# A change to a kernel

A Trainium2 kernel in raw Bass. Each change is traced through the code before it is run; then its result is given, and at the end why.

## The inputs

From the reference program:

~~~python
kernel_name = 'mk_decoder_preln_d4_seqx_r8_0f6668'
~~~

The reference program's inputs, by name, type and shape:

~~~text
x: float32 [64, 64, 128]
ctx_1024: float32 [64, 64, 128]
L0_attn_Wq: float32 [128, 128]
L0_attn_Wk: float32 [128, 128]
L0_attn_Wv: float32 [128, 128]
L0_attn_Wo: float32 [128, 128]
L0_attn_lq1: float32 [8]
L0_attn_lk1: float32 [8]
L0_attn_lq2: float32 [8]
L0_attn_lk2: float32 [8]
L0_attn_ln_g: float32 [16]
L0_attn_ln_b: float32 [16]
L0_ffn_q_node_w: float32 [15, 128]
L0_ffn_q_node_b: float32 [15]
L0_ffn_q_w1: float32 [16, 128, 64]
L0_ffn_q_b1: float32 [16, 64]
L0_ffn_q_w2: float32 [16, 64, 128]
L0_ffn_q_b2: float32 [16, 128]
L0_ffn_k_node_w: float32 [15, 128]
L0_ffn_k_node_b: float32 [15]
L0_ffn_k_w1: float32 [16, 128, 64]
L0_ffn_k_b1: float32 [16, 64]
L0_ffn_k_w2: float32 [16, 64, 128]
L0_ffn_k_b2: float32 [16, 128]
L0_ffn_v_node_w: float32 [15, 128]
L0_ffn_v_node_b: float32 [15]
L0_ffn_v_w1: float32 [16, 128, 64]
L0_ffn_v_b1: float32 [16, 64]
L0_ffn_v_w2: float32 [16, 64, 128]
L0_ffn_v_b2: float32 [16, 128]
L1_attn_Wqkv: float32 [128, 384]
L1_attn_bqkv: float32 [384]
L1_attn_Wout: float32 [128, 128]
L1_attn_bout: float32 [128]
L1_xattn_q_w: float32 [128, 128]
L1_xattn_k_w: float32 [128, 128]
L1_xattn_norm_w: float32 [128]
L1_xattn_gate_w: float32 [128, 128]
L1_xattn_gate_b: float32 [128]
L1_ffn_gate_w: float32 [128, 8]
L1_ffn_gate_b: float32 [8]
L1_ffn_sh_w1: float32 [128, 512]
L1_ffn_sh_b1: float32 [512]
L1_ffn_sh_w2: float32 [512, 128]
L1_ffn_sh_b2: float32 [128]
L1_ffn_ew1: float32 [8, 128, 512]
L1_ffn_eb1: float32 [8, 512]
L1_ffn_ew2: float32 [8, 512, 128]
L1_ffn_eb2: float32 [8, 128]
L2_attn_attention_mask: int32 [4, 512]
L2_attn_Wq: float32 [128, 128]
L2_attn_bq: float32 [128]
L2_attn_Wqa: float32 [128, 128]
L2_attn_bqa: float32 [128]
L2_attn_Wk: float32 [128, 128]
L2_attn_bk: float32 [128]
L2_attn_Wka: float32 [128, 128]
L2_attn_bka: float32 [128]
L2_attn_Wv: float32 [128, 128]
L2_attn_bv: float32 [128]
L2_attn_gamma: float32 [128]
L2_attn_beta: float32 [128]
L2_xattn_wq: float32 [128, 128]
L2_xattn_bq: float32 [128]
L2_xattn_wk: float32 [128, 128]
L2_xattn_bk: float32 [128]
L2_xattn_wv: float32 [128, 128]
L2_xattn_bv: float32 [128]
L2_xattn_wo: float32 [128, 128]
L2_xattn_bo: float32 [128]
L2_ffn_W1: float32 [512, 128]
L2_ffn_b1: float32 [512]
L2_ffn_W2: float32 [128, 512]
L2_ffn_b2: float32 [128]
L3_attn_Wq: float32 [128, 128]
L3_attn_bq: float32 [128]
L3_attn_Wk: float32 [128, 128]
L3_attn_bk: float32 [128]
L3_attn_Wv: float32 [128, 128]
L3_attn_bv: float32 [128]
L3_attn_Wo: float32 [128, 128]
L3_attn_bo: float32 [128]
L3_attn_gamma: float32 [128]
L3_attn_beta: float32 [128]
L3_attn_rel_bias: float32 [16, 32, 32]
L3_xattn_wq: float32 [4, 32, 32]
L3_xattn_wk: float32 [4, 32, 32]
L3_xattn_wv: float32 [4, 32, 32]
L3_xattn_bq: float32 [128]
L3_xattn_bk: float32 [128]
L3_xattn_bv: float32 [128]
L3_ffn_wr: float32 [8, 128]
L3_ffn_w1: float32 [8, 128, 512]
L3_ffn_b1: float32 [8, 512]
L3_ffn_w2: float32 [8, 512, 128]
L3_ffn_b2: float32 [8, 128]
~~~

## The kernel

This version passes the check below. Parts that the changes do not touch are left out, as marked.

~~~python
from contextlib import ExitStack
import concourse.bass as bass
from concourse import mybir
F32 = mybir.dt.float32
BF16 = mybir.dt.bfloat16
ALU = mybir.AluOpType
ACT = mybir.ActivationFunctionType
AX = mybir.AxisListType
P = 128
NB, SL = 64, 64
NT = NB * SL // P
GT = 4
NG = NT // GT
GN = GT * P
NH = 16
# ... lines 16 to 24 left out
ROWS = ["a1_bv", "a1_bo", "x1_gb", "x1_nw", "a2_bq", "a2_bk", "a2_bv", "a2_bqa", "a2_bka",
# ... lines 26 to 28 left out
        self.sem, self.per = sem, per
    def after(self, g, k=None):
        return g * self.per + (self.per if k is None else k)
class Chain:
    def __init__(self, sem, per):
        self.sem, self.per, self.k, self.base = sem, per, 0, 0
    def link(self, eng, ins, g=0):
# ... lines 36 to 44 left out
        self.sem, self.k, self.dyn = sem, 0, 0
    def link(self, eng, ins, g=None):
# ... lines 47 to 54 left out
def pipeline(eng, body, links=None, per=0):
# ... lines 56 to 65 left out
def flat(ap):
    return ap.rearrange("p a b -> p (a b)")
def bc(ap, axis, shape):
    return ap.unsqueeze(axis).to_broadcast(shape)
class Phase:
    def __init__(self, nc, tag):
        self.nc, self.tag, self.ctx, self.sems = nc, tag, ExitStack(), []
    def sb(self, name, shape, dt=F32):
        return self.ctx.enter_context(self.nc.sbuf_tensor(f"{self.tag}_{name}", shape, dt))
    def ps(self, name, shape, dt=F32):
        return self.ctx.enter_context(self.nc.psum_tensor(f"{self.tag}_{name}", shape, dt))
    def counter(self, name, per=1):
        s = self.nc.alloc_semaphore(f"{self.tag}_{name}")
        self.sems.append(s)
        return Signal(s, per)
# ... lines 81 to 94 left out
    def __init__(self, ph, tag="ln", width=1, out=None):
# ... lines 96 to 102 left out
        self.xn_ready = ph.counter(f"{tag}_xn_ready")
    def stats_part(self, v, chain, g, src, eps=LN_EPS):
# ... lines 105 to 147 left out
    ph = Phase(nc, "load")
# ... lines 149 to 156 left out
            sp.dma_start(k.rows[:, :, :], d["rows"].rearrange("p (r n) -> p r n", n=P)).then_inc(loaded.sem, 16)
# ... lines 158 to 161 left out
            act.dma_start(k.ident[:, :], d["ident"]).then_inc(made.sem, 16)
# ... lines 163 to 170 left out
def attention(nc, k, d, tag, q, kk, vv, o=None, kv="self", width=8, qb=None, kb=None, vb=None,
              ob=None, affine=None, bias=False, restricted=False, diff=None, fill=None):
    ph = Phase(nc, tag)
    W1 = width + 1
    cross = kv == "ctx"
    NS = NT
    stats = ph.sb("stats", [P, GT, 6])
# ... lines 178 to 188 stand in the diff
    mx = ph.sb("mx", [P, 2, NH])
# ... lines 190 to 195 left out
    S = ph.ps("S", [P, 2, 2, 512])
    TP = ph.ps("TP", [P, 2, 512])
    AV = ph.ps("AV", [P, 512])
    PJ = ph.ps("PJ", [P, 512])
# ... lines 200 to 210 stand in the diff
    v_product, v_ready = ph.counter("v_product"), ph.counter("v_ready")
    scores, shifted, weights = ph.counter("scores"), ph.counter("shifted"), ph.counter("weights", 2)
    em_ready = ph.counter("em_ready")
    turned, pT_half = ph.counter("turned", 2), ph.counter("pT_half", 2)
    values, values_taken = ph.counter("values"), ph.counter("values_taken")
    att_ready = ph.counter("att_ready")
    att_turned, attT_ready, projected = ph.counter("att_turned"), ph.counter("attT_ready"), ph.counter("projected")
# ... lines 218 to 232 left out
    if bias:
        relT = ph.sb("relT", [32, NH, 32])
        mt = ph.sb("mt", [32, 192])
        u = ph.sb("u", [32, NH, SL])
# ... lines 237 to 242 stand in the diff
    block = nc.Block()
    with block:
        @block.sync
        def _(sp):
            sp.dma_start(mask8[:, :], d["mask8"]).then_inc(setup_in.sem, 16)
            if diff:
                sp.dma_start(lq[:, :, :], d["lq"].rearrange("p (a b) -> p a b", b=8)).then_inc(setup_in.sem, 16)
            if bias:
                sp.dma_start(relT[:, :, :], d["relT"].rearrange("p (a b) -> p a b", b=32)).then_inc(setup_in.sem, 16)
                sp.dma_start(mt[:, :], d["interpT"]).then_inc(setup_in.sem, 16)
                sp.dma_start(causal[:, :], d["causal"]).then_inc(setup_in.sem, 16)
# ... lines 254 to 264 stand in the diff
                last = pool.memset(vx[64 * half:64 * half + 64, :, :, :, :, :].rearrange("p z a b c d -> p (z a b c d)"), 0.0)
            last.then_inc(setup_done.sem, 1)
            pool.wait_ge(setup_done.sem, 1)
            for half in range(2):
                col = vx[64 * half:64 * half + 64, :, :, :, half:NH:2, width].rearrange("p z a b c -> p (z a b) c")
                last = pool.memset(col, 1.0)
            last.then_inc(setup_done.sem, 1)
            pool.wait_ge(setup_done.sem, 2)
# ... lines 273 to 286 stand in the diff
                    xg = k.x[:, GT * g:GT * g + GT, :]
                    pool.wait_ge(xn_ready.sem, xn_ready.after(g))
# ... lines 289 to 314 left out
        def _(v):
# ... lines 316 to 341 left out
            def whole_norm(n):
                links.link(v, norm_stats(n))
                links.link(v, norm_gather(n))
# ... lines 345 to 355 stand in the diff
                    if vb is None:
                        last = v.tensor_copy(dst, src)
                    else:
                        bv = k.row(vb)[rows, :].rearrange("p (h w) -> p h w", w=width)[:, half:NH:2, :]
                        last = v.tensor_tensor(dst, src, bc(bv, 1, [64, GT, NH // 2, width]), ALU.add)
                if other:
                    last.then_inc(v_ready.sem, 1)
# ... lines 363 to 519 left out
        def _(act):
# ... lines 521 to 523 left out
            def normalize(n, tiles):
# ... lines 525 to 528 left out
                for t in tiles:
                    last = act.activation(xn[:, t, :], k.x[:, GT * n + t, :], ACT.Identity,
                                          bias=nmr[:, n % 2, t:t + 1], scale=rstd[:, n % 2, t:t + 1])
                if tiles[-1] == GT - 1:
                    last.then_inc(xn_ready.sem, 1)
            def take_x(n):
                act.wait_ge(x_turned.sem, x_turned.after(n))
                if affine:
                    last = act.activation(xT[:, :, :], pj, ACT.Identity, bias=k.col(affine[1]), scale=k.col(affine[0]))
# ... lines 538 to 546 stand in the diff
                    act.copy(qT[:, n % 2, :], PJ[:, :]).then_inc(q_ready.sem, 1)
                else:
                    act.activation(qT[:, n % 2, :], PJ[:, :], ACT.Identity, bias=k.col(qb)).then_inc(q_ready.sem, 1)
            def take_k(n):
                act.wait_ge(k_product.sem, k_product.after(n))
                if n and first_head:
                    act.wait_ge(kbd_pool.sem, kbd_pool.after(n - 1))
# ... lines 554 to 569 stand in the diff
                act.wait_ge(att_turned.sem, att_turned.after(g))
                if diff:
                    act.activation(attT[:, :, :], pj, ACT.Identity, bias=k.col("a0_b"), scale=k.col("a0_g")).then_inc(attT_ready.sem, 1)
                else:
                    act.copy(attT[:, :, :], pj).then_inc(attT_ready.sem, 1)
# ... lines 575 to 596 left out
            def late(g, t):
                if t < 3 and g and g + 1 < NG:
                    spread_keys(g + 1, ((0, 1, 2), (3, 4, 5), (6, 7))[t] if diff else ((4, 5), (6,), (7,))[t])
                if t == 0 and g + 2 < NG:
# ... lines 601 to 627 stand in the diff
                g, t = i // GT, i % GT
# ... lines 629 to 636 left out
        def _(pe):
            def turn_x(n, free):
                pe.wait_ge(*free)
                pe.wait_ge(xn_ready.sem, xn_ready.after(n))
# ... lines 641 to 667 stand in the diff
                if diff:
                    pe.wait_ge(att_ready.sem, att_ready.after(g))
                else:
                    pe.wait_ge(values_taken.sem, values_taken.after(GT * g + GT - 1))
                for t in range(GT):
                    last = pe.transpose(PJ[:, P * t:P * t + P], att[:, g % 2, t, :], k.ident[:, :])
                last.then_inc(att_turned.sem, 1)
# ... lines 675 to 704 left out
            def weigh(i):
# ... lines 706 to 710 left out
                for hp in range(HP):
                    if hp % 4 == 0:
                        pe.wait_ge(pT_half.sem, 2 * i + hp // 4 + 1)
                    for c in range(2):
                        last = pe.matmul(AV[64 * c:64 * c + 64, 2 * hp * W1:2 * (hp + 1) * W1], pT[:, hp, 64 * c:64 * c + 64],
# ... lines 716 to 728 stand in the diff
                    make_q(g + 2, (xT_ready.sem, xT_ready.after(g + 2)))
                if t == 3 and diff and g:
                    turn_att(g - 1, (kT_ready.sem, kT_ready.after(min(g + 2, NG - 1))))
            def late(g, t):
                if t == 1:
                    if g and finishing and not diff:
# ... lines 735 to 768 stand in the diff
            for i in range(NS):
# ... lines 770 to 781 left out
def warping(nc, k, d, tag):
    ph = Phase(nc, tag)
    dist_dram = nc.dram_tensor("dist_dram", (NB, SL, SL), F32, kind="Internal").ap()
# ... lines 785 to 790 left out
    ctxb = ph.sb("ctx", [P, NT, P])
# ... lines 792 to 796 left out
    xT, xsqT, cT = ph.sb("xT", [P, 2, GN]), ph.sb("xsqT", [P, 2, GN]), ph.sb("cT", [P, 2, GN])
    D = k.moe[0:NB, 0:SL * SL].rearrange("p (i j) -> p i j", i=SL)
    N = k.moe[0:NB, SL * SL:2 * SL * SL].rearrange("p (i j) -> p i j", i=SL)
    R = ph.sb("R", [NB, SP1, SP1])
    m = ph.sb("m", [NB, 3, CH, SL])
    go, stay = ph.sb("go", [NB, 2, CH, SL], BF16), ph.sb("stay", [NB, 2, CH, SL], BF16)
    mark = ph.sb("mark", [NB, 2, CH, SL])
# ... lines 804 to 810 stand in the diff
    written = [ph.counter(f"written{n}", 32) for n in range(len(batches))]
    d_in = [ph.counter(f"d_in{n}", 16) for n in range(len(batches))]
    var_ready, rstd_ready, xn_ready = ph.counter("var_ready"), ph.counter("rstd_ready"), ph.counter("xn_ready")
    x_turned, c_turned, factors = ph.counter("x_turned"), ph.counter("c_turned"), ph.counter("factors")
    squares, product, sums, roots = ph.counter("squares"), ph.counter("product"), ph.counter("sums"), ph.counter("roots")
    base_made, best_done, row_done = ph.counter("base_made"), ph.counter("best_done"), ph.counter("row_done")
# ... lines 817 to 822 stand in the diff
        @block.sync
        def _(sp):
            src = d["ctx"].rearrange("(t p) d -> p t d", p=P)
            for g in range(NG):
                sp.dma_start(ctxb[:, GT * g:GT * g + GT, :], src[:, GT * g:GT * g + GT, :]).then_inc(ctx_in[g].sem, 16)
                if g == 0:
                    sp.dma_start(iota2[:, :], d["iota2"]).then_inc(setup_in.sem, 16)
            dst = dist_dram.rearrange("(t c) i j -> c i t j", c=2)
# ... lines 831 to 953 left out
        def _(act):
# ... lines 955 to 962 left out
            def square_sums(g):
                if g >= 2:
                    act.wait_ge(squares.sem, squares.after(g - 2))
                for t in range(GT):
                    n = GT * g + t
                    last = act.activation(sq[:, g % 2, t, :], ctxb[:, n, :], ACT.Square, accum_out=aa[:, n:n + 1])
                last.then_inc(squares.sem, 1)
            def take_roots(n):
                lo, hi = batches[n]
# ... lines 972 to 977 stand in the diff
                for n, (lo, hi) in enumerate(batches):
# ... lines 979 to 984 stand in the diff
                if g >= 2:
                    pe.wait_ge(factors.sem, factors.after(g - 2))
                pe.wait_ge(ctx_in[g].sem, 16)
                for t in range(GT):
                    last = pe.transpose(TC[:, g % 2, P * t:P * t + P], ctxb[:, GT * g + t, :], k.ident[:, :])
                last.then_inc(c_turned.sem, 1)
# ... lines 991 to 994 left out
            def multiply(g):
# ... lines 996 to 998 left out
                for t in range(GT):
                    for c in range(2):
                        tok = slice(P * t + 64 * c, P * t + 64 * c + 64)
# ... lines 1002 to 1005 left out
            def align(g):
# ... lines 1007 to 1009 left out
                for t in range(GT):
                    for c in range(2):
# ... lines 1012 to 1024 stand in the diff
            last.then_inc(limits.sem, 1)
# ... lines 1026 to 1028 left out
def trees(nc, k, d, tag):
    ph = Phase(nc, tag)
    NC, LV, LH = 8, 16, 64
    BT, NBAT = 8, NT // 8
    NTL = NT + LV - 1
# ... lines 1034 to 1051 left out
    cnt, before = ph.sb("cnt", [P, 2 * LV]), ph.sb("before", [P, NBAT + 1, BT, 2 * LV], BF16)
# ... lines 1053 to 1066 left out
    qT = k.moe[:, 0:NB * SL].rearrange("p (g n) -> p g n", g=NG)
    kT = k.moe[:, NB * SL:2 * NB * SL].rearrange("p (g n) -> p g n", g=NG)
# ... lines 1069 to 1071 left out
    H, Y, PJ, SC = ph.ps("H", [P, 2, 512]), ph.ps("Y", [P, 512]), ph.ps("PJ", [P, 512]), ph.ps("SC", [P, 512])
# ... lines 1073 to 1079 left out
    setup_in, ones_made, cleared, consts = ph.counter("setup_in"), ph.counter("ones_made"), ph.counter("cleared"), ph.counter("consts")
    var_ready, rstd_ready, nmr_ready, xn_ready = (ph.counter(n) for n in ("var_ready", "rstd_ready", "nmr_ready", "xn_ready"))
    x_turned, xT_ready, node_scores, scored = (ph.counter(n) for n in ("x_turned", "xT_ready", "node_scores", "scored"))
# ... lines 1083 to 1093 left out
    k_turned, kT_ready, scores, shifted, weights = (ph.counter(n) for n in ("k_turned", "kT_ready", "scores", "shifted", "weights"))
    w_turned, wT_ready, sums, values, x_updated = (ph.counter(n) for n in ("w_turned", "wT_ready", "sums", "values", "x_updated"))
# ... lines 1096 to 1357 left out
            def take_k(g):
                act.wait_ge(k_turned.sem, k_turned.after(g))
                act.copy(kT[:, g, :], PJ[:, :]).then_inc(kT_ready.sem, 1)
# ... lines 1361 to 1399 left out
            def turn_x(g):
                pe.wait_ge(xn_ready.sem, xn_ready.after(g // 2))
                if g:
                    pe.wait_ge(xT_ready.sem, xT_ready.after(g - 1))
                for t in range(GT):
                    last = pe.transpose(PJ[:, P * t:P * t + P], xn[:, GT * g + t, :], k.ident[:, :])
                last.then_inc(x_turned.sem, 1)
# ... lines 1407 to 1554 left out
def memory_attention(nc, k, d, tag):
    ph = Phase(nc, tag)
    stats, mv = ph.sb("stats", [P, 2, GT, 6]), ph.sb("mv", [P, 2, GT, 2])
    var = ph.sb("var", [P, 2, 2, GT])
    root, nmr, up = ph.sb("root", [P, 2, 2, GT]), ph.sb("nmr", [P, 2, 2, GT]), ph.sb("up", [P, 2, GT])
# ... lines 1560 to 1579 stand in the diff
    x_updated = ph.counter("x_updated")
# ... lines 1581 to 1584 left out
    with nc.Block() as block:
        @block.sync
# ... lines 1587 to 1594 stand in the diff
        @block.gpsimd
        def _(pool):
            pool.memset(nv[:, :, :, P], 1.0)
            pool.memset(cv[:, :, :, P], 1.0)
# ... lines 1599 to 1667 left out
        def _(act):
            def normalize(g):
# ... lines 1670 to 1672 left out
                for t in range(GT):
                    last = act.activation(raw[:, t, :], k.x[:, GT * g + t, :], ACT.Identity,
                                          bias=nmr[:, g % 2, 1, t:t + 1], scale=root[:, g % 2, 1, t:t + 1])
# ... lines 1676 to 1678 left out
                for t in range(GT):
                    last = act.activation(xn[:, g % 4, t, :], k.x[:, GT * g + t, :], ACT.Identity,
                                          bias=nmr[:, g % 2, 0, t:t + 1], scale=root[:, g % 2, 0, t:t + 1])
                last.then_inc(xn_ready.sem, 1)
                act.wait_ge(xn_ready.sem, xn_ready.after(g))
                for t in range(GT):
                    xt = k.x[:, GT * g + t, :]
# ... lines 1686 to 1701 stand in the diff
                    act.mul(dst[:, :], PJ[:, n, :], float(P) ** -0.5 if n == 0 else 1.0).then_inc(products_taken.sem, 1)
            def exps(g):
# ... lines 1704 to 1707 left out
                for c in range(2):
                    rows = slice(64 * c, 64 * c + 64)
# ... lines 1710 to 1737 left out
        def _(pe):
            def turn(g):
                pe.wait_ge(n_ready.sem, n_ready.after(g))
                if g:
                    pe.wait_ge(z_ready.sem, z_ready.after(g - 1))
                    pe.wait_ge(products_taken.sem, products_taken.after(g - 1))
                for t in range(GT):
                    last = pe.transpose(PJ[:, 0, P * t:P * t + P], nv[:, g % 4, t, 0:P], k.ident[:, :])
                last.then_inc(turned.sem, 1)
                pe.wait_ge(xn_ready.sem, xn_ready.after(g))
# ... lines 1748 to 1760 stand in the diff
                for t in range(GT):
                    last = pe.matmul(PJ[:, 0, P * t:P * t + P], xT[:, P * t:P * t + P], k.mat("x1_g"), start=True, stop=True)
# ... lines 1763 to 1774 stand in the diff
            def turn_weights(g):
                pe.wait_ge(weights.sem, weights.after(g))
                for n in range(2):
                    if g:
                        pe.wait_ge(wT_ready.sem, wT_ready.after(g - 1, n + 1))
                    for i in range(4):
                        last = pe.transpose(TP[:, n, P * i:P * i + P], ebd[:, g % 2, 2 * n + i // 2, i % 2, :], k.ident[:, :])
                    last.then_inc(w_turned.sem, 1)
            def weigh(g):
# ... lines 1784 to 1789 stand in the diff
                    pe.matmul(out, eT[:, t, 0, :], nv[:, g % 4, t, :], start=True, stop=False)
                    last = pe.matmul(out, eT[:, t, 1, :], cv[:, g % 4, t, :], start=False, stop=True)
                last.then_inc(values.sem, 1)
            pe.wait_ge(setup_in.sem, 16)
# ... lines 1794 to 1807 left out
    ph = Phase(nc, tag)
# ... lines 1809 to 1814 left out
    hT, qT, mT = ph.sb("hT", [P, GN]), ph.sb("qT", [P, GN]), ph.sb("mT", [P, GN])
# ... lines 1816 to 1821 left out
    setup_in, bias_ready, scaled_bias = ph.counter("setup_in"), ph.counter("bias_ready"), ph.counter("scaled_bias")
    var_ready, rstd_ready, nmr_ready, xn_ready = (ph.counter(n) for n in ("var_ready", "rstd_ready", "nmr_ready", "xn_ready"))
    x_turned, hT_ready, qkv_product, qkv_ready = (ph.counter(n) for n in ("x_turned", "hT_ready", "qkv_product", "qkv_ready"))
    q_turned, qT_ready, m_turned, mT_ready, mixed_ready = (ph.counter(n) for n in (
        "q_turned", "qT_ready", "m_turned", "mT_ready", "mixed_ready"))
# ... lines 1827 to 1830 left out
    sums = [ph.counter(f"sums{n}") for n in range(2)]
# ... lines 1832 to 1981 left out
            def turn_x(g):
                pe.wait_ge(xn_ready.sem, xn_ready.after(g))
                if g:
                    pe.wait_ge(qT_ready.sem, qT_ready.after(g - 1))
                for t in range(GT):
                    last = pe.transpose(A[:, P * t:P * t + P], xn[:, g % 2, t, :], k.ident[:, :])
                last.then_inc(x_turned.sem, 1)
# ... lines 1989 to 2028 left out
def ternary(nc, k, d, tag):
    ph = Phase(nc, tag)
# ... lines 2031 to 2035 left out
    xT, h = ph.sb("xT", [P, 2, GN]), ph.sb("h", [P, 2, 4, GN])
    PJ, H, Y, G = ph.ps("PJ", [P, 512]), ph.ps("H", [P, 4, 512]), ph.ps("Y", [P, 2, 512]), ph.ps("G", [P, 2])
    setup_in, ones_made, abs_ready, gamma_sum, ternary_ready = (ph.counter(n) for n in (
        "setup_in", "ones_made", "abs_ready", "gamma_sum", "ternary_ready"))
    var_ready, rstd_ready, xn_ready = ph.counter("var_ready"), ph.counter("rstd_ready"), ph.counter("xn_ready")
    x_transposed, xT_ready, product = ph.counter("x_transposed"), ph.counter("xT_ready"), ph.counter("product")
# ... lines 2042 to 2162 left out
def routed(nc, k, d, tag, shared, store=None):
    ph = Phase(nc, tag)
    E, F = 8, 4
    CAP = max(8, int(max(1, NB * SL * 2 // E) * 1.25))
    BT, NBAT = 8, NT // 8
    BLK = 256
# ... lines 2169 to 2187 left out
    oh, at = ph.sb("oh", [P, 2, NT, E]), ph.sb("at", [P, 2, NT, E])
    sel, v0 = ph.sb("sel", [P, NT, E]), ph.sb("v0", [P, NT, E])
    cnt, before = ph.sb("cnt", [P, NBAT, E]), ph.sb("before", [P, NBAT + 1, BT, E])
# ... lines 2191 to 2197 left out
    PJ, LG, H, Y = ph.ps("PJ", [P, 2, 512]), ph.ps("LG", [P, 512]), ph.ps("H", [P, F, 512]), ph.ps("Y", [P, 512])
# ... lines 2199 to 2211 left out
        xTall = ph.sb("xT", [P, 2, 512])
# ... lines 2213 to 2215 left out
    setup_in, late_in, ones_made = ph.counter("setup_in"), ph.counter("late_in"), ph.counter("ones_made")
    links = ph.links("dve_links")
    var_ready, rstd_ready = ph.counter("var_ready"), ph.counter("rstd_ready")
    xn_ready, copied = ph.counter("xn_ready"), ph.counter("copied")
    x_turned, xT_ready, logits = ph.counter("x_turned", 2), ph.counter("xT_ready", 2), ph.counter("logits")
# ... lines 2221 to 2542 left out
            def turn_x(b):
                pe.wait_ge(xn_ready.sem, xn_ready.after(b))
                for n in range(2):
                    if b:
                        pe.wait_ge(xT_ready.sem, xT_ready.after(b - 1, n + 1))
                    for t in range(4):
                        last = pe.transpose(PJ[:, n, P * t:P * t + P], pay[:, 0, BT * b + 4 * n + t, 0:P], k.ident[:, :])
                    last.then_inc(x_turned.sem, 1)
# ... lines 2551 to 2721 left out
    rows = {
            "a1_bv": bqkv[:, 2].reshape(P), "a1_bo": i["L1_attn_bout"], "x1_gb": i["L1_xattn_gate_b"],
            "x1_nw": i["L1_xattn_norm_w"], "a2_bq": i["L2_attn_bq"], "a2_bk": i["L2_attn_bk"], "a2_bv": i["L2_attn_bv"],
            "a2_bqa": i["L2_attn_bqa"], "a2_bka": i["L2_attn_bka"], "x2_bv": i["L2_xattn_bv"], "x2_bo": i["L2_xattn_bo"],
            "a3_bv": i["L3_attn_bv"], "a3_bo": i["L3_attn_bo"], "x3_bv": i["L3_xattn_bv"], "f2_b2": i["L2_ffn_b2"]}
# ... lines 2727 to 2763 left out
def decoder(nc, d, out):
    k = Core()
    with ExitStack() as ctx:
        sb = lambda name, shape, dt=F32: ctx.enter_context(nc.sbuf_tensor(name, shape, dt))
# ... lines 2768 to 2770 left out
        k.rows = sb("rows", [P, len(ROWS), P])
        k.ident = sb("ident", [P, P])
# ... lines 2773 to 2775 left out
        rows = {"f1": 8 * NB * SL + 256, "f3": 8 * NB * SL}
        k.slots = {t: nc.dram_tensor(f"{t}_slots", (n, RW), F32, kind="Internal").ap() for t, n in rows.items()}
        k.back = {t: nc.dram_tensor(f"{t}_back", (2 * NB * SL + 10 * P, P), F32, kind="Internal").ap() for t in rows}
        k.slots_in = {t: ctx.enter_context(nc.semaphore(f"{t}_slots_in")) for t in rows}
# ... lines 2780 to 2785 stand in the diff
        k.col = lambda n: k.cols[:, COLS.index(n):COLS.index(n) + 1]
        k.row = lambda n: k.rows[:, ROWS.index(n), :]
# ... lines 2788 to 2809 left out
    ph = Phase(nc, "store")
# ... lines 2811 to 2829 left out
~~~

## The check

Each version is built for the chip and then run in the instruction-level simulator with its race detector on. The run must end, and the outputs must be finite and agree with the reference within bounds. A version can fail by a data race, a semaphore race, a deadlock, NaN or inf, wrong values, a read of memory that it has not written, or a refusal by the build. The simulator fills memory that was never written with NaN and refuses most reads of bytes that still belong to an earlier tile. The race detector takes semaphore waits and drains, with what follows from them, as order. Queue order serves between TensorE's matmuls and transposes, except in the row-tile case below; on another engine it does not order a compute instruction's write after an earlier compute instruction's read, whatever the distance. It also counts as data races, when nothing orders them, two engines on one PSUM bank and 32-partition quadrant, reads included; two matmuls from different row tiles of one tiling mode into one bank and quadrant; and two Pool instructions in which different Q7 cores both read or both write the same 16 partitions, the cores being counted from each operand's start partition. A wait on an engine's compute instruction covers its earlier compute instructions. Most reads of SBUF or PSUM bytes last written under another tensor's name are refused, padding included.

## Change 1, to the kernel above

~~~diff
--- before.py
+++ after.py
@@ -178,11 +178,10 @@
     mv = ph.sb("mv", [P, GT, 2])
     var, rstd, nmr = ph.sb("var", [P, GT]), ph.sb("rstd", [P, 2, GT]), ph.sb("nmr", [P, 2, GT])
     xn = ph.sb("xn", [P, GT, P])
-    ctxb = ph.sb("ctx", [P, GT, P]) if cross else None
+    vin = ph.sb("vin", [P, 2, GT, P]) if cross else None
     xT = ph.sb("xT", [P, GT, P])
-    cT = ph.sb("cT", [P, GT, P]) if cross else xT
     qT = ph.sb("qT", [P, 2, GN])
-    kT = ph.sb("kT", [P, GN])
+    kT = ph.sb("kT", [P, 2 if cross else 1, GN])
     kbd = ph.sb("kbd", [P, 2, 2 * GT, 8, SL])
     mask8 = ph.sb("mask8", [P, 8])
     vx = ph.sb("vx", [P, 2, GT, 2, NH, W1])
@@ -200,11 +199,10 @@
     av = AV[:, 0:NH * W1].rearrange("p (h w) -> p h w", w=W1)
     pj = PJ[:, :].rearrange("p (t n) -> p t n", t=GT)
     setup_in, setup_done = ph.counter("setup_in"), ph.counter("setup_done")
-    ctx_in = ph.counter("ctx_in", 16)
+    kv_in = [ph.counter(f"kv_in{r}", 32) for r in range(2)]
     var_ready, rstd_ready, xn_ready = ph.counter("var_ready"), ph.counter("rstd_ready"), ph.counter("xn_ready")
     nmr_ready = ph.counter("nmr_ready")
     x_turned, xT_ready = ph.counter("x_turned"), ph.counter("xT_ready")
-    c_turned, cT_ready = ph.counter("c_turned"), ph.counter("cT_ready")
     q_product, q_ready = ph.counter("q_product"), ph.counter("q_ready")
     k_product, kT_ready, kbd_ready = ph.counter("k_product"), ph.counter("kT_ready"), ph.counter("kbd_ready")
     kbd_pool = ph.counter("kbd_pool")
@@ -237,6 +235,13 @@
         causal = ph.sb("causal", [P, SL])
         bt = ph.sb("bt", [P, NH, SL])
         u_product, u_ready, bt_product = ph.counter("u_product"), ph.counter("u_ready"), ph.counter("bt_product")
+    def wait_keys(eng, n):
+        if cross:
+            eng.wait_ge(kv_in[n % 2].sem, kv_in[n % 2].after(n // 2))
+        else:
+            eng.wait_ge(kT_ready.sem, kT_ready.after(n))
+    def keys(n):
+        return kT[:, n % 2 if cross else 0, :]
     n_setup = 16 * (1 + (1 if diff else 0) + (3 if bias else 0))
     finishing = o is not None
     first_head = 0 if diff else 4
@@ -254,11 +259,16 @@
             if fill:
                 fill_slots(sp, k, d, fill)
             if cross:
-                src = d["ctx"].rearrange("(t p) d -> p t d", p=P)
-                for g in range(NG):
-                    if g:
-                        sp.wait_ge(c_turned.sem, c_turned.after(g - 1))
-                    sp.dma_start(ctxb[:, :, :], src[:, GT * g:GT * g + GT, :]).then_inc(ctx_in.sem, 16)
+                for sem in k.projected:
+                    sp.wait_ge(sem, k.projections)
+                for n in range(NG):
+                    if n >= 2:
+                        sp.wait_ge(kbd_pool.sem, kbd_pool.after(n - 2))
+                        sp.wait_ge(kbd_ready.sem, kbd_ready.after(n - 2))
+                        sp.wait_ge(v_ready.sem, v_ready.after(n - 2))
+                    at = slice(GN * n, GN * n + GN)
+                    sp.dma_start(kT[:, n % 2, :], k.memory[kk][:, at]).then_inc(kv_in[n % 2].sem, 16)
+                    sp.dma_start(flat(vin[:, n % 2, :, :]), k.memory[vv][:, at]).then_inc(kv_in[n % 2].sem, 16)
         @block.gpsimd
         def _(pool):
             for half in range(2):
@@ -273,14 +283,16 @@
             pool.wait_ge(setup_in.sem, n_setup)
             def norm_root(n):
                 pool.wait_ge(var_ready.sem, var_ready.after(n))
+                if n >= 2:
+                    pool.wait_ge(xn_ready.sem, xn_ready.after(n - 2))
                 pool.tensor_tensor(rstd[:, n % 2, :], var[:, :], k.neghalf[:, 0:GT], ALU.pow).then_inc(rstd_ready.sem, 1)
             def spread_half(n):
                 if first_head:
-                    pool.wait_ge(kT_ready.sem, kT_ready.after(n))
+                    wait_keys(pool, n)
                     if n >= 2:
                         pool.wait_ge(scores.sem, scores.after(GT * (n - 2) + GT - 1))
                     shape = [P, 2 * GT, 4, SL]
-                    pool.tensor_tensor(kbd[:, n % 2, :, 0:4, :], bc(kT[:, :].rearrange("p (b j) -> p b j", j=SL), 2, shape),
+                    pool.tensor_tensor(kbd[:, n % 2, :, 0:4, :], bc(keys(n).rearrange("p (b j) -> p b j", j=SL), 2, shape),
                                        mask8[:, 0:4].unsqueeze(1).unsqueeze(3).to_broadcast(shape), ALU.mult).then_inc(kbd_pool.sem, 1)
             def bias_x(g):
                 if ob is not None:
@@ -345,11 +357,15 @@
                 norm_var(n)
                 shift_mean(n)
             def take_v(n, other):
-                v.wait_ge(v_product.sem, v_product.after(n))
+                if cross:
+                    v.wait_ge(kv_in[n % 2].sem, kv_in[n % 2].after(n // 2))
+                else:
+                    v.wait_ge(v_product.sem, v_product.after(n))
                 for seq in range(2):
                     half = 1 - seq if other else seq
                     src_rows, rows = slice(64 * seq, 64 * seq + 64), slice(64 * half, 64 * half + 64)
-                    src = PJ[src_rows, :].rearrange("p (t h w) -> p t h w", t=GT, w=width)
+                    src = flat(vin[src_rows, n % 2, :, :]) if cross else PJ[src_rows, :]
+                    src = src.rearrange("p (t h w) -> p t h w", t=GT, w=width)
                     if not diff:
                         src = src[:, :, half:NH:2, :]
                     dst = vx[rows, n % 2, :, seq, half:NH:2, 0:width]
@@ -538,9 +554,6 @@
                 else:
                     last = act.copy(xT[:, :, :], pj)
                 last.then_inc(xT_ready.sem, 1)
-            def take_c(n):
-                act.wait_ge(c_turned.sem, c_turned.after(n))
-                act.copy(cT[:, :, :], pj).then_inc(cT_ready.sem, 1)
             def take_q(n):
                 act.wait_ge(q_product.sem, q_product.after(n))
                 if qb is None:
@@ -554,16 +567,16 @@
                 if n and diff:
                     act.wait_ge(kbd_ready.sem, kbd_ready.after(n - 1))
                 if kb is None:
-                    act.copy(kT[:, :], PJ[:, :]).then_inc(kT_ready.sem, 1)
+                    act.copy(keys(n), PJ[:, :]).then_inc(kT_ready.sem, 1)
                 else:
-                    act.activation(kT[:, :], PJ[:, :], ACT.Identity, bias=k.col(kb)).then_inc(kT_ready.sem, 1)
+                    act.activation(keys(n), PJ[:, :], ACT.Identity, bias=k.col(kb)).then_inc(kT_ready.sem, 1)
             def spread_keys(n, heads):
                 if heads[0] == first_head:
-                    act.wait_ge(kT_ready.sem, kT_ready.after(n))
+                    wait_keys(act, n)
                     if n >= 2:
                         act.wait_ge(scores.sem, scores.after(GT * (n - 2) + GT - 1))
                 for h in heads:
-                    last = act.activation(kbd[:, n % 2, :, h, :], kT[:, :].rearrange("p (b j) -> p b j", j=SL), ACT.Copy, scale=mask8[:, h:h + 1])
+                    last = act.activation(kbd[:, n % 2, :, h, :], keys(n).rearrange("p (b j) -> p b j", j=SL), ACT.Copy, scale=mask8[:, h:h + 1])
                 if heads[-1] == 7:
                     last.then_inc(kbd_ready.sem, 1)
             def take_att(g):
@@ -601,27 +614,26 @@
                     normalize(g + 2, (0, 1))
                 if t == 1 and diff and g + 2 < NG:
                     take_x(g + 2)
-                if t == 2 and cross and g + 2 < NG:
-                    take_c(g + 2)
-                if t == (2 if diff else 3) and g + 2 < NG:
+                if t == (2 if diff else 3) and not cross and g + 2 < NG:
                     take_k(g + 2)
+            if cross:
+                act.wait_ge(setup_in.sem, n_setup)
+                spread_keys(0, range(first_head, 8))
             normalize(0, range(GT))
             take_x(0)
-            if cross:
-                take_c(0)
             normalize(1, range(GT))
             take_q(0)
-            take_k(0)
-            act.wait_ge(setup_in.sem, n_setup)
-            spread_keys(0, range(first_head, 8))
+            if not cross:
+                take_k(0)
+                act.wait_ge(setup_in.sem, n_setup)
+                spread_keys(0, range(first_head, 8))
             if bias:
                 act.wait_ge(u_product.sem, 1)
                 act.copy(u[:, :, :].rearrange("p (a h) j -> p a (h j)", a=2), S[0:32, 0, :, :]).then_inc(u_ready.sem, 1)
             take_x(1)
-            if cross:
-                take_c(1)
             take_q(1)
-            take_k(1)
+            if not cross:
+                take_k(1)
             spread_keys(1, range(first_head, 8))
             exps(0)
             for i in range(NS):
@@ -641,27 +653,19 @@
                 for t in range(GT):
                     last = pe.transpose(PJ[:, P * t:P * t + P], xn[:, t, :], k.ident[:, :])
                 last.then_inc(x_turned.sem, 1)
-            def turn_c(n):
-                pe.wait_ge(xT_ready.sem, xT_ready.after(n))
-                pe.wait_ge(ctx_in.sem, ctx_in.after(n))
-                for t in range(GT):
-                    last = pe.transpose(PJ[:, P * t:P * t + P], ctxb[:, t, :], k.ident[:, :])
-                last.then_inc(c_turned.sem, 1)
             def make_q(n, free):
                 pe.wait_ge(*free)
                 pe.wait_ge(xT_ready.sem, xT_ready.after(n))
-                if cross:
-                    pe.wait_ge(cT_ready.sem, cT_ready.after(n))
                 pe.matmul(PJ[:, :], k.mat(q), xT[:, :, :], start=True, stop=True).then_inc(q_product.sem, 1)
             def make_k(n):
                 pe.wait_ge(q_ready.sem, q_ready.after(n))
-                pe.matmul(PJ[:, :], k.mat(kk), cT[:, :, :], start=True, stop=True).then_inc(k_product.sem, 1)
+                pe.matmul(PJ[:, :], k.mat(kk), xT[:, :, :], start=True, stop=True).then_inc(k_product.sem, 1)
             def make_v(n):
                 pe.wait_ge(kT_ready.sem, kT_ready.after(n))
                 if diff and n >= 3:
                     pe.wait_ge(x_updated.sem, x_updated.after(n - 3))
                 for t in range(GT):
-                    last = pe.matmul(PJ[:, P * t:P * t + P], cT[:, t, :], k.mat(vv), start=True, stop=True)
+                    last = pe.matmul(PJ[:, P * t:P * t + P], xT[:, t, :], k.mat(vv), start=True, stop=True)
                 last.then_inc(v_product.sem, 1)
             def turn_att(g, free):
                 pe.wait_ge(*free)
@@ -716,13 +720,18 @@
                                          vx[:, g % 2, t, c, 2 * hp:2 * hp + 2, :], start=True, stop=True)
                 last.then_inc(values.sem, 1)
             def early(g, t):
-                if t == 0 and g + 1 < NG:
+                if t == 0 and not cross and g + 1 < NG:
                     make_v(g + 1)
                 if t == 1 and g and finishing and not diff:
-                    turn_att(g - 1, (v_ready.sem, v_ready.after(min(g + 1, NG - 1))))
+                    if cross:
+                        turn_att(g - 1, (q_ready.sem, q_ready.after(min(g + 1, NG - 1))))
+                    else:
+                        turn_att(g - 1, (v_ready.sem, v_ready.after(min(g + 1, NG - 1))))
                 if t == 2 and not diff and g + 2 < NG:
                     if g and finishing:
                         turn_x(g + 2, (x_updated.sem, x_updated.after(g - 1)))
+                    elif cross:
+                        turn_x(g + 2, (q_ready.sem, q_ready.after(g + 1)))
                     else:
                         turn_x(g + 2, (v_ready.sem, v_ready.after(g + 1)))
                 if t == (2 if diff else 3) and g + 2 < NG:
@@ -735,34 +744,31 @@
                         project(g - 1)
                     if diff and g + 2 < NG:
                         turn_x(g + 2, (v_ready.sem, v_ready.after(g + 1)))
-                if t == 2 and cross and g + 2 < NG:
-                    turn_c(g + 2)
                 if t == 3 and diff and g:
                     project(g - 1)
-                if t == (2 if diff else 3) and g + 2 < NG:
+                if t == (2 if diff else 3) and not cross and g + 2 < NG:
                     make_k(g + 2)
             turn_x(0, (xn_ready.sem, 1))
-            if cross:
-                turn_c(0)
             make_q(0, (xT_ready.sem, 1))
-            make_k(0)
+            if not cross:
+                make_k(0)
             if bias:
                 pe.wait_ge(setup_in.sem, n_setup)
                 for h in range(NH):
                     last = pe.matmul(S[0:32, 0, h // 8, SL * (h % 8):SL * (h % 8) + SL], relT[:, h, :], mt[:, 128:192],
                                      start=True, stop=True)
                 last.then_inc(u_product.sem, 1)
-            make_v(0)
+            if not cross:
+                make_v(0)
             if bias:
                 pe.wait_ge(u_ready.sem, 1)
                 for n in range(2):
                     last = pe.matmul(S[:, 1, n, :], mt[:, 0:128], u[:, 8 * n:8 * n + 8, :], start=True, stop=True)
                 last.then_inc(bt_product.sem, 1)
-            turn_x(1, (v_ready.sem, 1))
-            if cross:
-                turn_c(1)
+            turn_x(1, (q_ready.sem, 1) if cross else (v_ready.sem, 1))
             make_q(1, (xT_ready.sem, 2))
-            make_k(1)
+            if not cross:
+                make_k(1)
             if bias:
                 pe.wait_ge(bt_ready.sem, 1)
             score(0)
@@ -804,7 +810,10 @@
     found, C = ph.sb("found", [NB, SL, 2]), ph.sb("C", [NB, SL + 1])
     low, high = ph.sb("low", [P, 2 * GT, SL], BF16), ph.sb("high", [P, 2 * GT, SL], BF16)
     path = ph.sb("path", [P, NT, SL])
+    jobs = (("x1_k", True, None), ("x2_k", True, "x2_bk"), ("x3_k", True, "x3_bk"), ("x2_v", False, None), ("x3_v", False, None))
+    stage = ph.sb("stage", [P, 2, len(jobs), GN])
     TX, TC, D2, OUT = ph.ps("TX", [P, 2, 512]), ph.ps("TC", [P, 2, 512]), ph.ps("D2", [P, 2, 512]), ph.ps("OUT", [P, 2, 512])
+    banks = (D2[:, 0, :], D2[:, 1, :], TX[:, 0, :], TX[:, 1, :], OUT[:, 0, :])
     bounds = TX[:, 0, 0:2 * NT].rearrange("p (a t) -> p a t", a=2)
     setup_in, made = ph.counter("setup_in"), ph.counter("made")
     ctx_in = [ph.counter(f"ctx_in{g}", 16) for g in range(NG)]
@@ -817,6 +826,8 @@
     going, marked = ph.counter("going", 2), ph.counter("marked")
     table_done, followed = ph.counter("table_done"), ph.counter("followed")
     spread, limits, path_ready, aligned, x_updated = (ph.counter(n) for n in ("spread", "limits", "path_ready", "aligned", "x_updated"))
+    m_turned, mT_ready = ph.counter("m_turned"), ph.counter("mT_ready")
+    projected, staged = ph.counter("projected", len(jobs)), ph.counter("staged", len(jobs))
     links = ph.links("dve_links")
     iota = iota2[:, 0:2 * SL:2]
     with nc.Block() as block:
@@ -972,6 +983,24 @@
                 act.wait_ge(sums.sem, sums.after(hi - 1))
                 at = dist[:, GT * lo:GT * hi, :]
                 act.activation(at, at, ACT.Sqrt).then_inc(roots.sem, 1)
+            def take_memory(g):
+                act.wait_ge(m_turned.sem, m_turned.after(g))
+                if g >= 2:
+                    act.wait_ge(projected.sem, projected.after(g - 2))
+                act.copy(cT[:, g % 2, :], TC[:, g % 2, :]).then_inc(mT_ready.sem, 1)
+            def stage_memory(g):
+                if g >= 2:
+                    act.wait_ge(k.projected[g % 2], 16 * len(jobs) * (g // 2))
+                for n, (name, turned, bias) in enumerate(jobs):
+                    act.wait_ge(projected.sem, projected.after(g, n + 1))
+                    dst = stage[:, g % 2, n, :]
+                    if bias is None:
+                        act.copy(dst, banks[n]).then_inc(staged.sem, 1)
+                    else:
+                        act.activation(dst, banks[n], ACT.Identity, bias=k.col(bias)).then_inc(staged.sem, 1)
+                act.wait_ge(staged.sem, staged.after(g))
+                for n, (name, turned, bias) in enumerate(jobs):
+                    act.dma_start(k.memory[name][:, GN * g:GN * g + GN], stage[:, g % 2, n, :]).then_inc(k.projected[g % 2], 16)
             for g in range(NG):
                 take_factors(g)
                 square_sums(g)
@@ -979,6 +1008,13 @@
                     if g == hi:
                         take_roots(n)
             take_roots(len(batches) - 1)
+            take_memory(0)
+            for g in range(NG):
+                if g + 1 < NG:
+                    take_memory(g + 1)
+                stage_memory(g)
+            for sem in k.projected:
+                act.wait_ge(sem, k.projections)
         @block.tensor
         def _(pe):
             def turn(g):
@@ -1012,13 +1048,41 @@
                         rows, n = slice(64 * c, 64 * c + 64), GT * g + t
                         last = pe.matmul(OUT[rows, g % 2, P * t:P * t + P], path[rows, n, :], ctxb[rows, n, :], start=True, stop=True)
                 last.then_inc(aligned.sem, 1)
+            def turn_memory(g):
+                if g >= 2:
+                    pe.wait_ge(mT_ready.sem, mT_ready.after(g - 2))
+                else:
+                    pe.wait_ge(factors.sem, factors.after(NG - 1))
+                for t in range(GT):
+                    last = pe.transpose(TC[:, g % 2, P * t:P * t + P], ctxb[:, GT * g + t, :], k.ident[:, :])
+                last.then_inc(m_turned.sem, 1)
+            def project_memory(g):
+                pe.wait_ge(mT_ready.sem, mT_ready.after(g))
+                if g == 0:
+                    pe.wait_ge(sums.sem, sums.after(NG - 1))
+                for n, (name, turned, bias) in enumerate(jobs):
+                    if g:
+                        pe.wait_ge(staged.sem, staged.after(g - 1, n + 1))
+                    if turned:
+                        last = pe.matmul(banks[n], k.mat(name), cT[:, g % 2, :], start=True, stop=True)
+                    else:
+                        for t in range(GT):
+                            tok = slice(P * t, P * t + P)
+                            last = pe.matmul(banks[n][:, tok], cT[:, g % 2, tok], k.mat(name), start=True, stop=True)
+                    last.then_inc(projected.sem, 1)
             pe.wait_ge(made.sem, 1)
             turn(0)
             for g in range(NG):
                 if g + 1 < NG:
                     turn(g + 1)
                 multiply(g)
+            turn_memory(0)
+            for g in range(NG):
+                if g + 1 < NG:
+                    turn_memory(g + 1)
+                project_memory(g)
             pe.wait_ge(followed.sem, SL)
+            pe.wait_ge(staged.sem, staged.after(NG - 1))
             for a in range(2):
                 for c in range(2):
                     last = pe.matmul(bounds[64 * c:64 * c + 64, a, :], C[:, a:a + SL], k.ident[0:NB, c:NB:2], start=True, stop=True)
@@ -1560,20 +1624,21 @@
     xn, raw = ph.sb("xn", [P, 4, GT, P]), ph.sb("raw", [P, GT, P])
     nv, cv = ph.sb("nv", [P, 4, GT, P + 1]), ph.sb("cv", [P, 4, GT, P + 1])
     mask = ph.sb("mask", [P, 2, SL])
-    nT, xT, cT = ph.sb("nT", [P, GN]), ph.sb("xT", [P, GN]), ph.sb("cT", [P, GN])
-    qT, kl, km = ph.sb("qT", [P, GN]), ph.sb("kl", [P, GN]), ph.sb("km", [P, GN])
+    nT, xT = ph.sb("nT", [P, GN]), ph.sb("xT", [P, GN])
+    qT, kl, km = ph.sb("qT", [P, GN]), ph.sb("kl", [P, GN]), ph.sb("km", [P, 2, GN])
     z, al = ph.sb("z", [P, GT, P]), ph.sb("al", [P, 3, GT, P])
     e, nmax, rs = ph.sb("e", [P, GT, P]), ph.sb("nmax", [P, GT]), ph.sb("rs", [P, GT])
     ebd = ph.sb("ebd", [P, 2, GT, 2, P])
     eT = ph.sb("eT", [P, GT, 2, P])
     hh = ph.sb("hh", [P, GT, P])
-    PJ, TP, AV, S = ph.ps("PJ", [P, 3, 512]), ph.ps("TP", [P, 2, 512]), ph.ps("AV", [P, 2, 512]), ph.ps("S", [P, GT, 2, SL])
+    PJ, TP, AV, S = ph.ps("PJ", [P, 2, 512]), ph.ps("TP", [P, 2, 512]), ph.ps("AV", [P, 2, 512]), ph.ps("S", [P, GT, 2, SL])
     setup_in, cleared = ph.counter("setup_in"), ph.counter("cleared")
     ctx_in = [ph.counter(f"ctx_in{r}", 16) for r in range(4)]
     var_ready, root_ready, nmr_ready = ph.counter("var_ready"), ph.counter("root_ready"), ph.counter("nmr_ready")
     raw_ready, xn_ready, n_ready, x_raised = ph.counter("raw_ready"), ph.counter("xn_ready"), ph.counter("n_ready"), ph.counter("x_raised")
-    turned, turned_taken = ph.counter("turned", 3), ph.counter("turned_taken", 3)
-    products, products_taken, gate = ph.counter("products", 3), ph.counter("products_taken", 3), ph.counter("gate")
+    km_in = [ph.counter(f"km_in{r}", 16) for r in range(2)]
+    turned, turned_taken = ph.counter("turned", 2), ph.counter("turned_taken", 2)
+    products, products_taken, gate = ph.counter("products", 2), ph.counter("products_taken", 2), ph.counter("gate")
     z_ready, alpha = ph.counter("z_ready"), ph.counter("alpha")
     scores, shifted, weights = ph.counter("scores"), ph.counter("shifted"), ph.counter("weights")
     w_turned, wT_ready, values, values_taken = ph.counter("w_turned", 2), ph.counter("wT_ready", 2), ph.counter("values"), ph.counter("values_taken")
@@ -1587,8 +1652,13 @@
         def _(sp):
             sp.dma_start(flat(mask[:, :, :]), d["mask2"]).then_inc(setup_in.sem, 16)
             src = d["ctx"].rearrange("(t p) d -> p t d", p=P)
+            for sem in k.projected:
+                sp.wait_ge(sem, k.projections)
             sp.wait_ge(cleared.sem, 1)
             for g in range(NG):
+                if g >= 2:
+                    sp.wait_ge(scores.sem, scores.after(g - 2))
+                sp.dma_start(km[:, g % 2, :], k.memory["x1_k"][:, GN * g:GN * g + GN]).then_inc(km_in[g % 2].sem, 16)
                 if g >= 4:
                     sp.wait_ge(values.sem, values.after(g - 4))
                 sp.dma_start(cv[:, g % 4, :, 0:P], src[:, GT * g:GT * g + GT, :]).then_inc(ctx_in[g % 4].sem, 16)
@@ -1686,16 +1756,16 @@
                     last = act.activation(xt, xt, ACT.Identity, bias=nmr[:, g % 2, 0, t:t + 1], scale=up[:, g % 2, t:t + 1])
                 last.then_inc(x_raised.sem, 1)
             def take_turned(g):
-                for n, dst in enumerate((nT, xT, cT)):
+                for n, dst in enumerate((nT, xT)):
                     act.wait_ge(turned.sem, turned.after(g, n + 1))
                     if g:
                         if n == 1:
                             act.wait_ge(gate.sem, gate.after(g - 1))
                         else:
-                            act.wait_ge(products.sem, products.after(g - 1, 2 if n == 0 else 3))
+                            act.wait_ge(products.sem, products.after(g - 1))
                     act.copy(dst[:, :], PJ[:, n, :]).then_inc(turned_taken.sem, 1)
             def take_products(g):
-                for n, dst in enumerate((qT, kl, km)):
+                for n, dst in enumerate((qT, kl)):
                     act.wait_ge(products.sem, products.after(g, n + 1))
                     if g:
                         act.wait_ge(scores.sem, scores.after(g - 1))
@@ -1748,13 +1818,9 @@
                 for t in range(GT):
                     last = pe.transpose(PJ[:, 1, P * t:P * t + P], xn[:, g % 4, t, :], k.ident[:, :])
                 last.then_inc(turned.sem, 1)
-                pe.wait_ge(ctx_in[g % 4].sem, ctx_in[g % 4].after(g // 4))
-                for t in range(GT):
-                    last = pe.transpose(PJ[:, 2, P * t:P * t + P], cv[:, g % 4, t, 0:P], k.ident[:, :])
-                last.then_inc(turned.sem, 1)
             def project(g):
-                for n, (w, src) in enumerate((("x1_q", nT), ("x1_k", nT), ("x1_k", cT))):
-                    pe.wait_ge(turned_taken.sem, turned_taken.after(g, n + 1))
+                for n, (w, src) in enumerate((("x1_q", nT), ("x1_k", nT))):
+                    pe.wait_ge(turned_taken.sem, turned_taken.after(g))
                     pe.matmul(PJ[:, n, :], k.mat(w), src[:, :], start=True, stop=True).then_inc(products.sem, 1)
             def make_gate(g):
                 pe.wait_ge(products_taken.sem, products_taken.after(g, 1))
@@ -1763,12 +1829,13 @@
                 last.then_inc(gate.sem, 1)
             def score(g):
                 pe.wait_ge(products_taken.sem, products_taken.after(g))
+                pe.wait_ge(km_in[g % 2].sem, km_in[g % 2].after(g // 2))
                 if g:
                     pe.wait_ge(shifted.sem, shifted.after(g - 1))
                 for b in range(2 * GT):
                     c, t = b % 2, b // 2
                     tok, rows = slice(SL * b, SL * b + SL), slice(64 * c, 64 * c + 64)
-                    pe.matmul(S[rows, t, 1, :], qT[:, tok], km[:, tok], start=True, stop=True)
+                    pe.matmul(S[rows, t, 1, :], qT[:, tok], km[:, g % 2, tok], start=True, stop=True)
                     pe.matmul(S[rows, t, 0, :], k.ident[rows, rows], mask[rows, 0, :], start=True, stop=False)
                     last = pe.matmul(S[rows, t, 0, :], qT[:, tok], kl[:, tok], start=False, stop=True)
                 last.then_inc(scores.sem, 1)
@@ -1784,6 +1851,8 @@
                 if g:
                     pe.wait_ge(values_taken.sem, values_taken.after(g - 1))
                 for t in range(GT):
+                    if t == 0:
+                        pe.wait_ge(ctx_in[g % 4].sem, ctx_in[g % 4].after(g // 4))
                     if t % 2 == 0:
                         pe.wait_ge(wT_ready.sem, wT_ready.after(g, t // 2 + 1))
                     out = AV[:, t // 2, (P + 1) * (t % 2):(P + 1) * (t % 2) + P + 1]
@@ -2780,6 +2849,9 @@
         k.leaf_slots = [nc.dram_tensor(f"leaf_slots{r}", (47 * P, P), F32, kind="Internal").ap() for r in range(2)]
         k.leaf_out = [nc.dram_tensor(f"leaf_out{r}", (47 * P, P), F32, kind="Internal").ap() for r in range(2)]
         k.leaf_in = ctx.enter_context(nc.semaphore("leaf_in"))
+        k.memory = {n: nc.dram_tensor(f"memory_{n}", (P, NB * SL), F32, kind="Internal").ap() for n in ("x1_k", "x2_k", "x2_v", "x3_k", "x3_v")}
+        k.projected = [ctx.enter_context(nc.semaphore(f"projected{r}")) for r in range(2)]
+        k.projections = 16 * len(k.memory) * NG // 2
         k.slots_loads = {"f1": 16, "f3": 32}
         k.f0_in, k.f3_in = (ctx.enter_context(nc.semaphore(n)) for n in ("f0_in", "f3_in"))
         k.mat = lambda n: k.mats[:, MATS.index(n), :]
~~~

### Trace

1. The hunks, in order.
 - Attention buffers: `ctxb` and `cT` go; `vin` [P,2,GT,P] arrives; `kT` gets two slots when `cross`.
 - Attention semaphores: `ctx_in`, `c_turned`, `cT_ready` go; `kv_in[0..1]` (32 per use) arrives.
 - Helpers `wait_keys` and `keys`.
 - SP: loads of `k.memory[kk]` and `k.memory[vv]` into `kT`, `vin`.
 - Pool: `norm_root` gains a wait on `xn_ready`; `spread_half` reads `keys(n)`.
 - DVE: `take_v` reads `vin` instead of `PJ` when `cross`.
 - ACT: `take_c` goes; `take_k` and the prologue become conditional.
 - PE: `turn_c` goes; `make_k`, `make_v` run only without `cross`; the `PJ` release waits use `q_ready`.
 - `warping`: `jobs`, `stage`, `banks`, `take_memory`, `stage_memory`, `turn_memory`, `project_memory`, semaphores `m_turned`, `mT_ready`, `projected`, `staged`.
 - `memory_attention`: `km` becomes two DMA slots with `km_in`; `PJ` drops to 2 banks; `turned` and `products` count 2 per group.
 - `decoder`: DRAM `k.memory`, semaphores `k.projected`, total `k.projections`.

2. Counts of `k.projected`. NT = 32 and NG = 8. `k.projections = 16 * len(k.memory) * NG // 2` = 16·5·4 = 320. Each parity has 4 groups of 5 DMAs at 16, which is 320. Before group 2 ACT waits for 16·5·1 = 80 on parity 0; before group 6, for 240. Each equals all earlier traffic of that parity, and no newer DMA is in flight there. These counts agree.

3. `warping` PSUM. Can `turn_memory(0)` overwrite a `TC` bank still being read? It waits `factors.after(7)`, the release the older `turn` also uses. `turn_memory(2)` waits `mT_ready.after(0)`, after ACT copied bank 0. `project_memory(0)` waits `sums.after(7)` for `D2`; `TX` was freed by `factors`, and `OUT` is used only later by `align`. The code that raises `factors` and `sums` is left out. For g = 1, job n waits `staged.after(0, n+1)` = n+1, after ACT emptied that bank. `bounds` lies in `TX` bank 0, behind `staged.after(7)` = 40. No open bank is visible.

4. `warping` SBUF. `take_memory(2)` rewrites `cT` slot 0 after `projected.after(0)` = 5, so all five jobs of group 0 have read it. `stage` slot 0 is rewritten at g = 2 only after the 80 above. The DMAs wait `staged.after(g)` = 5(g+1), so every copy has finished. Deadlock? ACT does `take_memory(0)`, `take_memory(1)`, `stage_memory(0)`; PE does `turn_memory(0)`, `turn_memory(1)`, `project_memory(0)`. At g = 1, `take_memory(2)` needs `projected` at 5, already met. The last trip has no next turn. This ring moves.

5. `memory_attention`. `km` slot 0 for g = 2 loads after `scores.after(0)`; `score(2)` waits `km_in[0]` at 32. The increment for g = 2 cannot precede `score(0)`'s wait at 16, since SP waits for that score. `project(g)` now waits for both copies; ACT's second copy needs `gate.after(g - 1)`, and `turn(g)` already waits `z_ready.after(g - 1)`, downstream of that gate. `PJ[:, 0]` and `PJ[:, 1]` are re-turned after `products_taken.after(g - 1)` = 2g. `weigh` takes over the `ctx_in` wait before reading `cv`. Those edges hold.

6. Attention key slots. `wait_keys(eng, 2)` needs `kv_in[0]` at 64, two DMAs of 16 for n = 0 and two for n = 2. SP issues n = 2 after `kbd_pool`, `kbd_ready` and `v_ready` of n = 0, so all three readers are past their waits at 32. n = 7 uses `kv_in[1]` at 128. Neither semaphore mixing nor slot reuse is exposed.

7. `PJ` without the key and value products. `turn_x(1)` waits `q_ready` 1, after ACT read `PJ`. At g = 3, `turn_att(2)` waits `q_ready.after(4)` = 5; `turn_x(5)` waits `x_updated.after(2)`, after `project(2)`. At g = 7, `turn_att(6)` waits `q_ready.after(7)` and the values of tile 27; the DVE order around the update of group 5 is left out. `rstd` slot reuse has the new `xn_ready.after(n - 2)`, and `nmr` follows through `rstd_ready`. Nothing to report here.

8. `take_v`, operands. The source becomes `src = flat(vin[src_rows, n % 2, :, :]) if cross else PJ[src_rows, :]`. `flat` gives [64, 512], and the split t = 4, h = 16, w = 8 fits. The layout agrees with `warping`: the v jobs put tokens on partitions and `P * t` columns per tile. Bytes come under the name `vin` before the wait at 32. Is the instruction legal on its new memory?

9. With a value bias the instruction is `v.tensor_tensor(dst, src, bc(bv, ...), ALU.add)`, where `bv = k.row(vb)[rows, :]`. With `other` true and seq = 0: half = 1, `src_rows` = 0..63, `rows` = 64..127. So `src` starts at partition 0 and `bv` at partition 64. Seq = 1 reverses them: 64 against 0. `k.row` is a view of `k.rows`, an SBUF tensor. Formerly `src` was PSUM, so only one input was SBUF; now both are, starting in quadrants 0 and 2.

10. The Trainium skill (VectorE: DVE Perf Modes) states that the compiler back end compares the start partitions of the SBUF inputs of `tensor_tensor` and refuses the instruction with NCC_IBIR297 when they differ, and that such an instruction can also hang the chip. Is the path taken? `take_v` only skips the add when `vb is None`. ROWS carries `x2_bv` and `x3_bv`, the value biases of the two cross attentions whose `x2_v` and `x3_v` are now projected without bias (`("x2_v", False, None)`). The calls are left out, but the biases must be added somewhere, and this line is the printed place. With `other` false the starts agree at 0/0 and 64/64, so only the `other` pass breaks the rule, on every group.

11. Remaining: `stage` adds 2·5·512·4 = 20 KiB in `warping`; that total cannot be formed from the printed lines. The bias `x2_bk` moves to `k.col(bias)`, the same accessor `take_k` uses.

12. Weighing. The handshakes traced close by counted waits. The fault found is static and independent of schedule: two SBUF inputs of one VectorE `tensor_tensor` with different start partitions. It should be met at the build, before any run. The forecast is a refusal, with some doubt because the calls passing `vb` are not printed.

Verdict before the run: the build refuses it (chance of passing: 8 in 100).

### Result

The version passed the check. It also gave the right result on a Trainium2 chip.

## Why change 1 passed

A near version failed with a data race:

~~~text
RaceCondition: Single-core race (core 0)
WRITE(x2_rstd) without proper synchronization with prior op READ(x2_rstd) which is Activation instruction #1375, but this WRITE is only synchronized with Activation instructions through #1370.
Prior Instruction I-18060 : ACT Activation wait:S[x2_nmr_ready]>=1 out=[dt.float32@x2_xn_set:[[512, 128], [1, 128]]] in=[dt.float32@x_set:[[4096, 128], [1, 128]], dt.float32@x2_nmr_set:[[8, 128], [1, 1]], dt.float32@x2_rstd_set:[[8, 128], [1, 1]], 0] func=ActivationFunctionType.Identity 
[cut]
~~~

From that version to this one:

~~~diff
--- before.py
+++ after.py
@@ -284,4 +284,6 @@
             def norm_root(n):
                 pool.wait_ge(var_ready.sem, var_ready.after(n))
+                if n >= 2:
+                    pool.wait_ge(xn_ready.sem, xn_ready.after(n - 2))
                 pool.tensor_tensor(rstd[:, n % 2, :], var[:, :], k.neghalf[:, 0:GT], ALU.pow).then_inc(rstd_ready.sem, 1)
             def spread_half(n):
~~~

The weak place is the two-slot `rstd`. Pool's `norm_root(2)` writes slot 0, which ACT's `normalize(0)` reads as `scale=rstd[:, n % 2, t:t + 1]`. In the old kernel `spread_half` made Pool wait on `kT_ready`. ACT raised that in `take_k(0)`, issued after `normalize(0)` and `normalize(1)`, so any Pool write behind that wait was ordered after both reads. The order of the calls in the Pool stream is not printed.

For `cross`, `wait_keys` now waits on `kv_in`, raised by DMAs. For n = 0 and 1 this says nothing about ACT's work in this phase; from n = 2, SP's wait on `kbd_ready` reaches ACT only through `spread_keys(n - 2)`. The new prologue also puts `spread_keys(0, ...)` before `normalize(0)`. The lines that restore the order are `if n >= 2:` and `pool.wait_ge(xn_ready.sem, xn_ready.after(n - 2))`: at n = 2 they need 1, raised by the last activation of `normalize(0)`. The pass shows that the added wait makes no deadlock.

The near version differs only by these two lines. Its message names WRITE(x2_rstd) against the READ in #1375, whose `S[x2_nmr_ready]>=1` marks `normalize(0)`; the write was ordered only through #1370. Four head copies before #1375 would fill the gap, likely. The writer's line is cut, but the two added lines act only in `norm_root` at n >= 2, and `norm_root(2)` is the first of these to write the slot that `normalize(0)` reads. The rule, from the check, is that a write on one engine needs a semaphore path from an earlier read on another engine.

The trace in hindsight. Step 10 went wrong. It took the add `v.tensor_tensor(dst, src, bc(bv, 1, [64, GT, NH // 2, width]), ALU.add)` as all but certain for the cross calls, and the skill page's NCC_IBIR297 as sure to be met; step 12 called this a fault found and kept only some doubt. The printed `if vb is None:` leaves a plain copy open, and a row named `x2_bv` does not show that it is passed as `vb`; "this is the printed place" was a guess. The partition arithmetic of step 9 is right if the add runs. The pass does not tell which branch ran: if the add did, the result disagrees with the page's refusal. A chip hang needs the page's further conditions, which step 10 never tested.

Step 7 gave the real risk half a sentence: it cited the new wait without noting that `spread_half` had lost its ACT-raised wait. Its claim that `nmr` follows through `rstd_ready` rests on lines not printed.

To carry over. When a wait on a compute engine's semaphore is replaced by one on a DMA's, list which other buffers' reuse the old wait had ordered, and find a new path for each. Do not forecast a build refusal from a branch whose selecting argument is not printed.
